# Attention-guard path of the node phase: placement of the per-node score-column matmuls on the tensor engine, and the semaphore used for the global-maximum copy

A Trainium2 kernel in raw Bass, reviewed for correctness before it was run.

## The reference

~~~python
import numpy as np
import jax
import jax.numpy as jnp
def _softmax(x, axis=-1):
    return jax.nn.softmax(x, axis=axis)
def _gelu(x):
    return jax.nn.gelu(x, approximate=True)
def _silu(x):
    return jax.nn.silu(x)
def _sigmoid(x):
    return jax.nn.sigmoid(x)
def _layernorm(x, axis=-1, eps=1e-05):
    m = jnp.mean(x, axis=axis, keepdims=True)
    v = jnp.var(x, axis=axis, keepdims=True)
    return (x - m) / jnp.sqrt(v + eps)
def _scatter_add(tgt, idx, src, axis=0):
    return tgt.at[idx].add(src)
def _segment_sum(src, seg, n):
    return jax.ops.segment_sum(src, seg, n)
kernel_name = 'mk_gnn_resnorm_d2_gnn_r32_6052f0'
def setup_inputs(seed: int=0):
    np.random.seed(seed)
    _w = jnp.asarray
    def _rec_inputs():
        import jax
        import jax.numpy as jnp
        _gk = jax.random.key(seed)
        x = -0.0006008 + 1.001 * jax.random.normal(jax.random.fold_in(_gk, 1), (3125, 128), jnp.float32)
        _s = jax.random.randint(jax.random.fold_in(_gk, 2), (50000,), 0, 3125, jnp.int32)
        _d = jax.random.randint(jax.random.fold_in(_gk, 3), (50000,), 0, 3125, jnp.int32)
        _loop = jnp.arange(3125, dtype=jnp.int32)
        src = jnp.concatenate([_s, _d, _loop])
        dst = jnp.concatenate([_d, _s, _loop])
        _o = jnp.argsort(dst, stable=True)
        src = src[_o]
        dst = dst[_o]
        edge_attr_20 = jax.random.uniform(jax.random.fold_in(_gk, 12), (103125, 20), jnp.float32, 0.0, 1)
        edge_weight = jax.random.uniform(jax.random.fold_in(_gk, 14), (103125,), jnp.float32, 0.0, 0.999998)
        return (x, src, dst, edge_attr_20, edge_weight)
    x, src, dst, edge_attr_20, edge_weight = _rec_inputs()
    def _L0_gnn_setup():
        import jax, jax.numpy as jnp
        import numpy as np
        N_ATOMS = 625
        N_PAIRS = 20000
        N_BASIS = 128
        N_FILTERS = 128
        N_RBF = 20
        def ssp(v):
            return jax.nn.softplus(v) - jnp.log(2.0)
        key = jax.random.key(seed)
        ks = jax.random.split(key, 16)
        s = 0.05
        return {'x': jax.random.normal(ks[0], (N_ATOMS, N_BASIS), dtype=jnp.float32), 'f_ij': jax.random.uniform(ks[1], (N_PAIRS, N_RBF), dtype=jnp.float32), 'rcut_ij': jax.random.uniform(ks[2], (N_PAIRS,), dtype=jnp.float32), 'idx_i': jax.random.randint(ks[3], (N_PAIRS,), 0, N_ATOMS), 'idx_j': jax.random.randint(ks[4], (N_PAIRS,), 0, N_ATOMS), 'W_in': jax.random.normal(ks[5], (N_BASIS, N_FILTERS), dtype=jnp.float32) * s, 'b_in': jnp.zeros((N_FILTERS,), dtype=jnp.float32), 'Wf1': jax.random.normal(ks[6], (N_RBF, N_FILTERS), dtype=jnp.float32) * s, 'bf1': jnp.zeros((N_FILTERS,), dtype=jnp.float32), 'Wf2': jax.random.normal(ks[7], (N_FILTERS, N_FILTERS), dtype=jnp.float32) * s, 'bf2': jnp.zeros((N_FILTERS,), dtype=jnp.float32), 'Wo1': jax.random.normal(ks[8], (N_FILTERS, N_BASIS), dtype=jnp.float32) * s, 'bo1': jnp.zeros((N_BASIS,), dtype=jnp.float32), 'Wo2': jax.random.normal(ks[9], (N_BASIS, N_BASIS), dtype=jnp.float32) * s, 'bo2': jnp.zeros((N_BASIS,), dtype=jnp.float32)}
    _L0_gnn_all = _L0_gnn_setup()
    _L0_gnn_in = {k: v for k, v in _L0_gnn_all.items() if k in ('W_in', 'b_in', 'Wf1', 'bf1', 'Wf2', 'bf2', 'Wo1', 'bo1', 'Wo2', 'bo2')}
    del _L0_gnn_all
    def _L1_gnn_setup():
        import jax, jax.numpy as jnp
        import numpy as np
        N_NODES = 50000
        N_EDGES = 50000
        DIM = 128
        SLOPE = 0.2
        key = jax.random.key(seed)
        ks = jax.random.split(key, 9)
        indices = jax.random.randint(ks[0], (2, N_EDGES), 0, N_NODES)
        features = jax.random.normal(ks[1], (N_NODES, DIM), dtype=jnp.float32)
        W1_w = jax.random.normal(ks[2], (DIM, DIM), dtype=jnp.float32) * 0.05
        W1_b = jax.random.normal(ks[3], (DIM,), dtype=jnp.float32) * 0.05
        W2_w = jax.random.normal(ks[4], (DIM, DIM), dtype=jnp.float32) * 0.05
        W2_b = jax.random.normal(ks[5], (DIM,), dtype=jnp.float32) * 0.05
        Watt_w = jax.random.normal(ks[6], (DIM, DIM), dtype=jnp.float32) * 0.05
        Watt_b = jax.random.normal(ks[7], (DIM,), dtype=jnp.float32) * 0.05
        a = jax.random.normal(ks[8], (2 * DIM, 1), dtype=jnp.float32) * 0.05
        return {'indices': indices, 'features': features, 'num_nodes': N_NODES, 'W1_w': W1_w, 'W1_b': W1_b, 'W2_w': W2_w, 'W2_b': W2_b, 'Watt_w': Watt_w, 'Watt_b': Watt_b, 'a': a}
    _L1_gnn_all = _L1_gnn_setup()
    _L1_gnn_in = {k: v for k, v in _L1_gnn_all.items() if k in ('W1_w', 'W1_b', 'W2_w', 'W2_b', 'Watt_w', 'Watt_b', 'a')}
    del _L1_gnn_all
    return {'x': x, 'src': src, 'dst': dst, 'edge_attr_20': edge_attr_20, 'edge_weight': edge_weight, 'L0_gnn_W_in': _L0_gnn_in['W_in'], 'L0_gnn_b_in': _L0_gnn_in['b_in'], 'L0_gnn_Wf1': _L0_gnn_in['Wf1'], 'L0_gnn_bf1': _L0_gnn_in['bf1'], 'L0_gnn_Wf2': _L0_gnn_in['Wf2'], 'L0_gnn_bf2': _L0_gnn_in['bf2'], 'L0_gnn_Wo1': _L0_gnn_in['Wo1'], 'L0_gnn_bo1': _L0_gnn_in['bo1'], 'L0_gnn_Wo2': _L0_gnn_in['Wo2'], 'L0_gnn_bo2': _L0_gnn_in['bo2'], 'L1_gnn_W1_w': _L1_gnn_in['W1_w'], 'L1_gnn_W1_b': _L1_gnn_in['W1_b'], 'L1_gnn_W2_w': _L1_gnn_in['W2_w'], 'L1_gnn_W2_b': _L1_gnn_in['W2_b'], 'L1_gnn_Watt_w': _L1_gnn_in['Watt_w'], 'L1_gnn_Watt_b': _L1_gnn_in['Watt_b'], 'L1_gnn_a': _L1_gnn_in['a']}
def reference(x, src, dst, edge_attr_20, edge_weight, L0_gnn_W_in, L0_gnn_b_in, L0_gnn_Wf1, L0_gnn_bf1, L0_gnn_Wf2, L0_gnn_bf2, L0_gnn_Wo1, L0_gnn_bo1, L0_gnn_Wo2, L0_gnn_bo2, L1_gnn_W1_w, L1_gnn_W1_b, L1_gnn_W2_w, L1_gnn_W2_b, L1_gnn_Watt_w, L1_gnn_Watt_b, L1_gnn_a):
    import jax
    import jax.numpy as jnp
    def _L0_gnn_ref(x, f_ij, rcut_ij, idx_i, idx_j, W_in, b_in, Wf1, bf1, Wf2, bf2, Wo1, bo1, Wo2, bo2):
        import jax, jax.numpy as jnp
        import numpy as np
        N_ATOMS = 625
        N_PAIRS = 20000
        N_BASIS = 128
        N_FILTERS = 128
        N_RBF = 20
        def ssp(v):
            return jax.nn.softplus(v) - jnp.log(2.0)
        n_atoms = x.shape[0]
        h = x @ W_in + b_in
        Wij = ssp(f_ij @ Wf1 + bf1) @ Wf2 + bf2
        Wij = Wij * rcut_ij[:, None]
        x_ij = h[idx_j] * Wij
        agg = jax.ops.segment_sum(x_ij, idx_i, num_segments=n_atoms)
        out = ssp(agg @ Wo1 + bo1) @ Wo2 + bo2
        return out
    def _L1_gnn_ref(indices, features, num_nodes, W1_w, W1_b, W2_w, W2_b, Watt_w, Watt_b, a):
        import jax, jax.numpy as jnp
        import numpy as np
        N_NODES = 50000
        N_EDGES = 50000
        DIM = 128
        SLOPE = 0.2
        src, dst = (indices[0], indices[1])
        d = W1_w.shape[1]
        h_att = features @ Watt_w + Watt_b
        a1, a2 = (a[:d], a[d:])
        e = jax.nn.leaky_relu(h_att[src] @ a1 + h_att[dst] @ a2, SLOPE)
        e = e - jnp.max(e)
        exp_e = jnp.exp(e)
        denom = jax.ops.segment_sum(exp_e, dst, num_segments=num_nodes)
        alpha = exp_e / (denom[dst] + 1e-09)
        h_msg = features @ W1_w + W1_b
        weighted = h_msg[src] * alpha
        h_neigh = jax.ops.segment_sum(weighted, dst, num_segments=num_nodes)
        h_self = features
        sum_h = h_self + h_neigh
        prod_h = h_self * h_neigh
        return jax.nn.leaky_relu(sum_h + prod_h @ W2_w + W2_b, SLOPE)
    edge_index = jnp.stack([src, dst])
    x = _layernorm(x + _L0_gnn_ref(x, edge_attr_20, edge_weight, src, dst, L0_gnn_W_in, L0_gnn_b_in, L0_gnn_Wf1, L0_gnn_bf1, L0_gnn_Wf2, L0_gnn_bf2, L0_gnn_Wo1, L0_gnn_bo1, L0_gnn_Wo2, L0_gnn_bo2), axis=-1)
    x = _layernorm(x + _L1_gnn_ref(edge_index, x, 3125, L1_gnn_W1_w, L1_gnn_W1_b, L1_gnn_W2_w, L1_gnn_W2_b, L1_gnn_Watt_w, L1_gnn_Watt_b, L1_gnn_a), axis=-1)
    return x
_drawn_inputs = setup_inputs
def setup_inputs(seed=0):
    import zlib
    import numpy as np
    out = dict(_drawn_inputs(seed))
    spreads = {'L0_gnn_b_in': (0.0, 0.275),
     'L0_gnn_bf1': (0.0, 0.768),
     'L0_gnn_bf2': (0.0, 0.41),
     'L0_gnn_bo1': (0.0, 2.0),
     'L0_gnn_bo2': (0.0, 0.8)}
    factors = {'edge_attr_20': 8.0,
     'edge_weight': 3.139,
     'L0_gnn_Wf1': 4.096,
     'L0_gnn_Wf2': 3.863,
     'L1_gnn_Watt_w': 4.788,
     'L1_gnn_Watt_b': 200.0,
     'L1_gnn_a': 4.962}
    for name, (base, spread) in spreads.items():
        noise = np.random.default_rng([zlib.crc32(name.encode()), seed]).standard_normal(out[name].shape)
        drawn = base * np.exp(spread * noise) if base else spread * noise
        out[name] = jnp.asarray(drawn.astype(out[name].dtype))
    for name, factor in factors.items():
        out[name] = (out[name] * factor).astype(out[name].dtype)
    return out
~~~

## The kernel before

This version passed the check below.

Parts that the change does not touch are left out, as marked.

~~~python
import math
from contextlib import ExitStack
import concourse.bass as bass
from concourse import mybir
F32 = mybir.dt.float32
BF16 = mybir.dt.bfloat16
I32 = mybir.dt.int32
I16 = mybir.dt.int16
U8 = mybir.dt.uint8
ALU = mybir.AluOpType
ACT = mybir.ActivationFunctionType
AX = mybir.AxisListType.X
P = 128
N, D = 3125, 128
NB = -(-N // P)
NP = NB * P
CB = 5
NC = NB // CB
CN = CB * P
Q = 126
QN = NB * Q
CQ = CB * Q
E, RBF = 103125, 20
WG = 1024
NG = -(-E // WG)
EP = NG * WG
NT = EP // P
HALF = 512
TQ = HALF // P
TG = WG // P
PAD_DST = 4095
MR = D + 2
W = 6
KT = 3
NK = QN // W
NPAIR = NK * KT
NKT = Q // W
TP = NKT * KT
GB = 3
GP = GB * KT
KW = NB * W
OR = 2
YARD = 17536
SC = 7
TGR = NKT // GB
MAXP = -(-SC * P // KT) - 1
CS_HIGH, CS_LOW, CS_RUN, CS_UNDER, CS_BELOW, CS_PASSES = 9, 10, 11, 13, 14, 19
ROUND = 12582912.0
HG = 5
HB = NB // HG
WN = 42
NWIN = -(-NP // WN)
RW = D + 1
GS = (0, 21, 42, 60, 70, 80, 87, 94, NG)
NS = len(GS) - 1
KS = (8, 8, 7, 4, 4, 3, 3, 3)
LOOPS = [(max(0, (GS[s] * WG * N // E - 16) // P), min(NB, (GS[s + 1] * WG * N // E + 16) // P + 1)) for s in range(NS)]
KF = [[KS[s] + (LOOPS[s][0] <= w < LOOPS[s][1]) for w in range(NB)] for s in range(NS)]
KM = max(KS) + 1
SEG = [g * TG for g in GS]
TS = [SEG[s + 1] - SEG[s] for s in range(NS)]
TB = -(-NT // P)
RB = (0, 32, *range(P, NT, P), NT)
NRB = len(RB) - 1
OBS = [-(-NB // (512 // (RB[b + 1] - RB[b]))) for b in range(NRB)]
R2 = 32 + NB
RMAX = 24
NH = NG * 2
XR = 4
BR = 8
QT, QT_LATE = 7, 10
LATE = 2 * NG - 14
LAG = 8
LEAD = 5
LN2 = 0.6931471805599453
EPS = 1e-5
SLOPE = 0.2
LOW = -1e30
HEAD = 60.0
LN_GUARD = math.log(1e-9)
CR = 4
EARLY = 7
def build(nc, a, out):
    ctx = ExitStack()
    with ctx:
        def sb(name, shape, dt=F32):
            return ctx.enter_context(nc.sbuf_tensor(name, shape, dt))
        def sem(name):
            return ctx.enter_context(nc.semaphore(name))
        def sems(name, n):
            return [sem(f"{name}{k}") for k in range(n)]
        def dram(name, shape, dt=F32):
            return nc.dram_tensor(name, shape, dt).ap()
# ... lines 94 to 103 left out
        ps_v = ctx.enter_context(nc.psum_tensor("ps_v", [P, 2, 512], F32))
        ps_wh = ctx.enter_context(nc.psum_tensor("ps_wh", [P, 2, 2, 512], F32))
        ps_d = ctx.enter_context(nc.psum_tensor("ps_d", [P, 2, 512], F32))
        ps_all = [ps_wh[:, k // 2, k % 2, :] for k in range(4)] + [ps_d[:, 0, :], ps_d[:, 1, :], ps_v[:, 0, :]]
        ps_v_flat = ps_v[:, :, :].rearrange("p a n -> p (a n)")
        ps_d_flat = ps_d[:, :, :].rearrange("p a n -> p (a n)")
        ident = sb("ident", [P, P])
# ... lines 111 to 144 left out
        def held(name, shape, dt=F32):
            return edges.enter_context(nc.sbuf_tensor(name, shape, dt))
# ... lines 147 to 318 left out
        with ExitStack() as prep:
            def tmp(name, shape, dt=F32):
                return prep.enter_context(nc.sbuf_tensor(name, shape, dt))
# ... lines 322 to 340 left out
            RK_PREP = 13
# ... lines 342 to 414 left out
            CONST_LOADS = [
# ... lines 416 to 493 left out
            def _(pe):
# ... lines 495 to 563 left out
                for j in range(2):
                    nc.tensor.matmul(ps_v[:, j, :], wf1[:], f_t[:, 0, j * HALF:(j + 1) * HALF], start=True,
                                     stop=True).then_inc(v_done, 1)
            @block.vector
# ... lines 568 to 717 left out
        with ExitStack() as conv:
            def tmp(name, shape, dt=F32):
                return conv.enter_context(nc.sbuf_tensor(name, shape, dt))
# ... lines 721 to 780 left out
            WINDOWS = [(s, w) for s in range(NS) for w in range(NB)]
            SETS, LAST_SET, FIRST_HALF = [], [], []
# ... lines 783 to 802 left out
            SET_AT = {k: m for m, (k, _) in enumerate(SETS)}
            HALVES = k
            NEEDED = [max(FIRST_HALF[n] - LEAD, SETS[LAST_SET[n - BR]][0] if n >= BR else 0) for n in range(len(WINDOWS))]
# ... lines 806 to 811 left out
            RANKED = [(b, k) for b in range(1, NRB) for k in range(OBS[b])]
            RANK_FROM = 1
            RK_ALL = RK_PREP + 8
            R_FROM = 24
            P_FROM = R_FROM + 16
            C_FROM = P_FROM + 10
            C_LAST = NH - 12
            BANKS = [(0, 7), (7, 14), (14, 21), (21, 25)]
            NGR = NB * TGR
# ... lines 821 to 1013 left out
            def _(pe):
                n_win = value(pe, ctrl[0:1, NG:NG + 1], NWIN, 1)
                def hidden(j, rows):
                    return nc.tensor.matmul(ps_v[:, j, :], wf1[:], rows, start=True, stop=True)
                def bias(j):
                    nc.tensor.matmul(ps_wh[:, j, 0, :], ones3[:], cf3[:], start=True, stop=False, skip_group_check=True)
# ... lines 1020 to 1195 left out
            def _(act):
                n_win = value(act, ctrl[0:1, NG:NG + 1], NWIN, 1)
                def softplus(n, j, early=0):
                    act.wait_ge(v_done, n + early)
                    need(act, log_done, n - 1)
                    nc.scalar.activation(sp_abs[:], ps_v[:, j, :], ACT.Abs).then_inc(abs_done, 1)
                    act.wait_ge(abs_done, n)
                    nc.scalar.activation(sp_abs[:], sp_abs[:], ACT.Exp, scale=-1.0).then_inc(exp_done, 1)
# ... lines 1204 to 1298 left out
            def _(dve):
# ... lines 1300 to 1304 left out
                def rectified(j):
                    return nc.vector.scalar_tensor_tensor(filt[:, j, :], ps_v[:, j, :], 0.0, sp_log[:, j, :], ALU.max,
                                                          ALU.add)
                def product(j, r):
# ... lines 1309 to 1710 left out
        with ExitStack() as nodes:
            def tmp(name, shape, dt=F32):
                return nodes.enter_context(nc.sbuf_tensor(name, shape, dt))
# ... lines 1714 to 1725 left out
            s2_low = tmp("s2_low", [P, 1])
            low_less = tmp("low_less", [P, 1])
            low_gate = tmp("low_gate", [P, 1])
            s1_top = tmp("s1_top", [P, 1])
            s1_all = tmp("s1_all", [1, 1])
            gate_top = tmp("gate_top", [P, 1])
            s1_bias = tmp("s1_bias", [P, 1])
            s2_bias = tmp("s2_bias", [P, 1])
            part_bias = tmp("part_bias", [P, 1])
            eps_part = tmp("eps_part", [P, 1])
            best = tmp("best", [P, NB])
            none_low = tmp("none_low", [P, NB])
            raised = tmp("raised", [P, NB])
            cand = tmp("cand", [P, NB])
            cand_max = tmp("cand_max", [P, 1])
            all_max = tmp("all_max", [1, 1])
            top_e = tmp("top_e", [P, 1])
            top_bent = tmp("top_bent", [P, 1])
            eps_bias = tmp("eps_bias", [P, 1])
            eps_raw = tmp("eps_raw", [Q, NB])
            eps_col = tmp("eps_col", [Q, NB])
            c_in = tmp("c_in", [P, CR, CB, HG, Q])
            raw = tmp("raw", [Q, NC - 2, CB, D + 1])
            denom = tmp("denom", [Q, CB])
            inv = tmp("inv", [Q, CB])
            neigh = tmp("neigh", [Q, CB, D])
            prod = tmp("prod", [P, CQ])
            total = tmp("total", [P, CQ])
            sloped = tmp("sloped", [Q, CB, D])
            steep = tmp("steep", [Q, CB, D])
            y = x1[0:Q, :, :]
            x_in = sem("x_node_in")
            mask_in = sems("mask_in", 2)
            c2_mm = sem("c2_mm")
            c2_sb = sem("c2_sb")
            x_c2 = sem("x_c2")
            o1_mm = sem("o1_mm")
            o1_abs = sem("o1_abs")
            o1_exp = sem("o1_exp")
            o1_log = sem("o1_log")
            o1_pos = sem("o1_pos")
            o1_sp = sem("o1_sp")
            z_mm = sem("z_mm")
            z_sum = sem("z_sum")
            stat_done = sem("stat_done")
            aggr_done = sem("aggr_done")
            var_done = sem("var_done")
            std_done = sem("std_done")
            rstd_done = sem("rstd_done")
            x1_done = sem("x1_done")
            xt_mm = sem("xt_mm")
            xt_done = sem("xt_done")
            xt_zero = sem("xt_zero")
            s2_mm = sem("s2_mm")
            s2_done = sem("s2_done")
            msg_mm = sem("msg_mm")
            msg_done = sem("msg_done")
            gm = sem("gm")
            linked_done = sem("linked_done")
            turned = sem("turned")
            top_here = sem("top_here")
            spread = sem("spread")
            parts_done = sem("parts_done")
            gates_done = sem("gates_done")
            msg_scaled = sem("msg_scaled")
            s2_cols = sem("s2_cols")
            eps_made = sem("eps_made")
            c_here = sems("c_here", CR)
            w_done = sem("w_done")
            a_used = sem("a_used")
            raw_done = sem("raw_done")
            den_done = sem("den_done")
            inv_done = sem("inv_done")
            neigh_done = sem("neigh_done")
            nt_mm = sem("nt_mm")
            mix_done = sem("mix_done")
            y_mm = sem("y_mm")
            slope_done = sem("slope_done")
            steep_done = sem("steep_done")
            y_done = sem("y_done")
            norm_done = sem("norm_done")
            stored = sem("stored")
            UNITS = [(c, h) for c in range(NC) for h in range(HB)]
            PARTS = [slice(0, NC - 2), slice(NC - 2, NC - 1), slice(NC - 1, NC)]
            KEPT = NC - 2
            HOPS = 3
            TOP_AT = NB - EARLY - HOPS
            FROM = TOP_AT + 3
            AVERAGE_AT = {FROM: 0, FROM + 1: 1, FROM + 2: 2, FROM + 4: 3}
            MIX_AT = {FROM + 1: 0, FROM + 2: 1, FROM + 3: 2, FROM + 5: 3}
            FINISH_AT = {FROM + 2: 0, FROM + 3: 1, FROM + 4: 2, FROM + 6: 3}
            GM_S1, GM_MAX, GM_EPS = 4, 12, 15
            def rows_of(k):
                return slice(PARTS[k].start * CB, PARTS[k].stop * CB)
            def num(c, b, n):
                return ps_wh[0:Q, c % 2, b // 3, b % 3 * MR:b % 3 * MR + n]
            def sums_of(c, k):
                n = (3, 2)[k]
                return ps_wh[0:Q, c % 2, k, 0:n * MR].rearrange("p (b m) -> p b m", m=MR)[:, :, 0:D + 1]
            def z_flat(c):
                return (ps_v_flat, ps_d_flat)[c % 2]
            def turn_flat(c):
                return (ps_v_flat, ps_wh[:, 1, :, :].rearrange("p a n -> p (a n)"))[c % 2]
            block = nodes.enter_context(nc.Block())
            @block.sync
            def _(sp):
                def load_mask(g):
                    if g >= 2:
                        sp.wait_ge(linked_done, (g - 1) * HG)
                    sp.dma_start(mask[:, g % 2, :, :, :],
                                 m_tab[:, :, g * HG:(g + 1) * HG, :].rearrange("t p h n -> p t h n")).then_inc(
                                     mask_in[g % 2], 16)
                def load_counts(n):
                    c, h = UNITS[n]
                    if n >= CR:
                        sp.wait_ge(a_used, n - CR + 1)
                    sp.dma_start(c_in[:, n % CR, :, :, :],
                                 c_tab[c * CB:(c + 1) * CB, :, h * HG:(h + 1) * HG, :].rearrange("t p h n -> p t h n")
                                 ).then_inc(c_here[n % CR], 16)
                sp.dma_start(x1[0:Q, :, :], a["x_rows"][0:QN, :].rearrange("(b p) d -> p b d", p=Q)).then_inc(x_in, 16)
                masks = 2
                for g in range(masks):
                    load_mask(g)
                for n in range(len(UNITS)):
                    while n >= CR and masks < HB and (masks - 1) * HG <= EARLY + HOPS + n - CR:
                        load_mask(masks)
                        masks += 1
                    load_counts(n)
                assert masks == HB
                whole = N // Q
                for c in range(NC):
                    sp.wait_ge(norm_done, c + 1)
                    n = min(CB, whole - c * CB)
                    sp.dma_start(out[c * CQ:c * CQ + n * Q, :].rearrange("(b p) d -> p b d", p=Q),
                                 y[:, c * CB:c * CB + n, :]).then_inc(stored, 16)
                sp.dma_start(out[whole * Q:N, :], y[0:N - whole * Q, whole, :]).then_inc(stored, 16)
                sp.wait_ge(stored, (NC + 1) * 16)
            @block.gpsimd
            def _(pool):
                nc.gpsimd.memset(x1_t[:, QN:NP], 0.0).then_inc(xt_zero, 1)
                pool.wait_ge(x_in, 16)
                pool.wait_ge(c2_sb, 1)
                for c in range(NC):
                    xs = x1[0:Q, c * CB:(c + 1) * CB, :]
                    nc.gpsimd.tensor_tensor(xs, xs, c2_b[0:Q, :].unsqueeze(1).to_broadcast([Q, CB, D]),
                                            ALU.add).then_inc(x_c2, 1)
            @block.tensor
            def _(pe):
                def o1(c):
                    if c >= 2:
                        pe.wait_ge(o1_pos, c - 1)
                    for k in range(2):
# ... lines 1878 to 1897 left out
                    mm.then_inc(xt_mm, 1)
                def s2(c):
                    pe.wait_ge(xt_done, c + 1)
                    need(pe, s2_done, c)
                    for k in range(2):
                        mm = nc.tensor.matmul(ps_d[:, k, 0:CQ // 2], wa2b[:],
                                              x1_t[:, c * CQ + k * (CQ // 2):c * CQ + (k + 1) * (CQ // 2)],
                                              start=True, stop=True)
                    mm.then_inc(s2_mm, 1)
                def message(c):
                    need(pe, msg_done, c)
                    for b in range(CB):
                        o = ps_wh[:, 0, b // 3, b % 3 * MR:(b % 3 + 1) * MR]
                        nc.tensor.matmul(o, x1_t[:, (c * CB + b) * P:(c * CB + b + 1) * P], w1x[:], start=True,
                                         stop=False)
                        mm = nc.tensor.matmul(o, ones_row[:, 0:P], b1x[:], start=False, stop=True)
                    mm.then_inc(msg_mm, 1)
                def turn_tops(column, ready):
                    pe.wait_ge(gm, ready)
                    nc.tensor.matmul(ps_v[0:1, 0, 0:P], column, ident[:], start=True, stop=True).then_inc(turned, 1)
                def spread_top(top, ready):
                    pe.wait_ge(gm, ready)
                    nc.tensor.matmul(ps_v[:, 1, 0:1], ones_row[:, 0:P], top, start=True, stop=True).then_inc(spread, 1)
                def score_columns():
                    for t in range(NB):
                        mm = nc.tensor.matmul(ps_d[0:Q, 1, 256 + t:257 + t], x1_t[:, t * Q:(t + 1) * Q], wa2b[:, 0:1],
                                              start=True, stop=True)
                    mm.then_inc(s2_cols, 1)
                def turn_back(c):
                    pe.wait_ge(neigh_done, c + 1)
                    need(pe, mix_done, c * 2)
                    for b in range(CB):
                        mm = nc.tensor.matmul(ps_v_flat[:, b * P:b * P + Q], neigh[:, b, :], ident[0:Q, 0:Q], start=True,
                                              stop=True)
                    mm.then_inc(nt_mm, 1)
                def output(c):
                    pe.wait_ge(mix_done, c * 2 + 1)
                    need(pe, steep_done, c)
                    for b in range(CB):
                        nc.tensor.matmul(ps_d_flat[0:Q, b * P:(b + 1) * P], prod[:, b * Q:(b + 1) * Q], w2[:],
                                         start=b % 4 == 0, stop=False, skip_group_check=True)
                    pe.wait_ge(mix_done, c * 2 + 2)
                    for b in range(CB):
                        mm = nc.tensor.matmul(ps_d_flat[0:Q, b * P:(b + 1) * P], total[:, b * Q:(b + 1) * Q], ident[:],
                                              start=False, stop=True, skip_group_check=True)
                    mm.then_inc(y_mm, 1)
                nc.tensor.matmul(ps_d[:, 0, 0:D], ones_row[:, 0:P], c2row[:], start=True, stop=True).then_inc(c2_mm, 1)
                o1(0)
                for c in range(NC):
                    if c + 1 < NC:
                        o1(c + 1)
                    z(c)
                turn(0)
                for c in range(NC):
                    if c + 1 < NC:
                        turn(c + 1)
                    s2(c)
                pe.wait_ge(xt_zero, 1)
                for c in range(NC):
                    message(c)
                turn_tops(s1_top[:], GM_S1)
                spread_top(s1_all[:], GM_S1 + 1)
                for n, (c, h) in enumerate(UNITS):
                    if c == 0:
                        pe.wait_ge(msg_scaled, (h + 1) * HG)
                    if h == 0 and c >= 2:
                        pe.wait_ge(raw_done, c - 1)
                    for k in range(HG):
                        pe.wait_ge(w_done, n * HG + k + 1)
                        for b in range(CB):
                            mm = nc.tensor.matmul(num(c, b, D + 1), c_in[:, n % CR, b, k, :], msg_sb[:, h * HG + k, 0:D + 1],
                                                  start=h == 0 and k == 0 and b % 3 == 0, stop=h == HB - 1 and k == HG - 1,
                                                  skip_group_check=True)
                    mm.then_inc(a_used, 1)
                    if n == 3:
                        score_columns()
                    if n == TOP_AT:
                        turn_tops(cand_max[:], GM_MAX)
                    if n == TOP_AT + 1:
                        spread_top(all_max[:], GM_MAX + 1)
                    if n in MIX_AT:
                        output(MIX_AT[n])
                    if n in AVERAGE_AT:
                        turn_back(AVERAGE_AT[n])
                turn_back(NC - 1)
                output(NC - 1)
            @block.scalar
            def _(act):
                def gate_chunk(c):
                    nc.scalar.activation(gates[:, c * CQ:(c + 1) * CQ], s2_b[:, c * CQ:(c + 1) * CQ], ACT.Exp,
                                         bias=s2_bias[:, 0:1], scale=SLOPE - 1.0).then_inc(gates_done, 1)
                def keep(c):
                    act.wait_ge(a_used, (c + 1) * HB)
                    nc.scalar.activation(raw[:, c, 0:3, :], sums_of(c, 0), ACT.Copy)
                    nc.scalar.activation(raw[:, c, 3:CB, :], sums_of(c, 1), ACT.Copy).then_inc(raw_done, 1)
                def divided(c):
                    act.wait_ge(inv_done, c + 1)
                    need(act, nt_mm, c)
                    for b in range(CB):
                        o = raw[:, c, b, 0:D] if c < KEPT else num(c, b, D)
                        ins = nc.scalar.activation(neigh[:, b, :], o, ACT.Copy, scale=inv[:, b:b + 1])
                    ins.then_inc(neigh_done, 1)
                def slope(c):
                    act.wait_ge(y_mm, c + 1)
                    need(act, steep_done, c)
                    nc.scalar.activation(sloped[:, :, :], ps_d_flat[0:Q, 0:CB * P].rearrange("p (b d) -> p b d", d=D),
                                         ACT.Copy, scale=SLOPE).then_inc(slope_done, 1)
                def deviation(k):
                    act.wait_ge(var_done, NC + PARTS[k].stop)
                    r = rows_of(k)
                    nc.scalar.activation(ln_std[0:Q, r], ln_var[0:Q, r], ACT.Sqrt).then_inc(std_done, 1)
                act.wait_ge(c2_mm, 1)
                nc.scalar.activation(c2_b[:], ps_d[:, 0, 0:D], ACT.Copy).then_inc(c2_sb, 1)
                for c in range(NC):
                    act.wait_ge(o1_mm, c + 1)
                    need(act, o1_log, c)
                    nc.scalar.activation(n_abs[:, :, :], ps_wh[:, c % 2, :, 0:CQ // 2], ACT.Abs,
                                         bias=bo1[:, 0:1]).then_inc(o1_abs, 1)
                    act.wait_ge(o1_abs, c + 1)
                    nc.scalar.activation(n_exp[:, :, :], n_abs[:, :, :], ACT.Exp, scale=-1.0).then_inc(o1_exp, 1)
                    act.wait_ge(o1_exp, c + 1)
                    if c >= 2:
                        act.wait_ge(o1_sp, c - 1)
                    nc.scalar.activation(n_log[:, c % 2, :, :], n_exp[:, :, :], ACT.Ln, bias=1.0).then_inc(o1_log, 1)
                act.wait_ge(var_done, NC)
                nc.scalar.activation(ln_std[0:Q, :], ln_var[0:Q, :], ACT.Sqrt).then_inc(std_done, 1)
                for c in range(NC):
                    act.wait_ge(xt_mm, c + 1)
                    nc.scalar.activation(x1_t[:, c * CQ:(c + 1) * CQ].rearrange("p (b n) -> p b n", n=Q),
                                         slots(turn_flat(c), P, Q), ACT.Copy).then_inc(xt_done, 1)
                for c in range(NC):
                    act.wait_ge(msg_mm, c + 1)
                    nc.scalar.activation(msg_sb[:, c * CB:c * CB + 3, :].rearrange("p b d -> p (b d)"),
                                         ps_wh[:, 0, 0, 0:3 * MR], ACT.Copy)
                    nc.scalar.activation(msg_sb[:, c * CB + 3:(c + 1) * CB, :].rearrange("p b d -> p (b d)"),
                                         ps_wh[:, 0, 1, 0:2 * MR], ACT.Copy).then_inc(msg_done, 1)
                act.wait_ge(gm, GM_S1 + 4)
                nc.scalar.activation(s1_gate[:], msg_sb[:, :, MR - 1], ACT.Exp, bias=s1_bias[:, 0:1],
                                     scale=1.0 - SLOPE).then_inc(parts_done, 1)
# ... lines 2037 to 2047 left out
                act.wait_ge(s2_cols, 1)
                act.wait_ge(gm, GM_EPS)
                nc.scalar.activation(eps_raw[:], ps_d[0:Q, 1, 256:256 + NB], ACT.Exp, bias=eps_bias[0:Q, 0:1],
                                     scale=-1.0).then_inc(eps_made, 1)
# ... lines 2052 to 2062 left out
            def _(dve):
# ... lines 2064 to 2085 left out
                    nc.vector.tensor_tensor(n_sp[:, c % 2, :].rearrange("p (k n) -> p k n", k=2), n_pos[:, c % 2, :, :],
                                            n_log[:, c % 2, :, :], ALU.add).then_inc(o1_sp, 1)
                    if c:
                        rows(c - 1)
                rows(NC - 1)
                dve.wait_ge(std_done, 1)
                nc.vector.reciprocal(ln_rstd[0:Q, :], ln_std[0:Q, :]).then_inc(rstd_done, 1)
                dve.wait_ge(rstd_done, 1)
                for c in range(NC + 2):
                    if c < NC:
                        for b in range(CB):
                            k = c * CB + b
                            ins = nc.vector.tensor_scalar(x1[0:Q, k, :], x1[0:Q, k, :], ln_mean[0:Q, k:k + 1],
                                                          ln_rstd[0:Q, k:k + 1], ALU.subtract, ALU.mult)
                        ins.then_inc(x1_done, 1)
                    if c >= 2:
                        dve.wait_ge(s2_mm, c - 1)
                        nc.vector.tensor_reduce(s2_lows[:, c - 2, :], ps_d[:, :, 0:CQ // 2], AX, ALU.min)
                        nc.vector.tensor_copy(s2_b[:, (c - 2) * CQ:(c - 1) * CQ].rearrange("p (k n) -> p k n", k=2),
                                              ps_d[:, :, 0:CQ // 2]).then_inc(s2_done, 1)
                done = [0]
                def link(ins):
                    done[0] += 1
                    ins.then_inc(gm, 1)
                    dve.wait_ge(gm, done[0])
                def masked_best(h):
                    if h % HG == 0:
                        dve.wait_ge(mask_in[h // HG % 2], (h // HG // 2 + 1) * 16)
                    if h >= 2:
                        dve.wait_ge(linked_done, h - 1)
                    nc.vector.tensor_tensor_reduce(linked[:, h % 2, :].rearrange("p (t n) -> p t n", n=Q),
                                                   mask[:, h // HG % 2, :, h % HG, :],
                                                   s2_b.rearrange("p (t n) -> p t n", n=Q), 1.0, 0.0, ALU.mult,
                                                   ALU.max, best[:, h:h + 1]).then_inc(linked_done, 1)
                def weights(n):
                    c, h = UNITS[n]
                    if n == 0:
                        dve.wait_ge(parts_done, 1)
                    if h == 0:
                        dve.wait_ge(gates_done, c + 1)
                    dve.wait_ge(c_here[n % CR], (n // CR + 1) * 16)
                    for k in range(HG):
                        counts_here = c_in[:, n % CR, :, k, :]
                        nc.vector.scalar_tensor_tensor(counts_here,
                                                       gates[:, c * CQ:(c + 1) * CQ].rearrange("p (t n) -> p t n", n=Q),
                                                       s1_gate[:, h * HG + k:h * HG + k + 1], counts_here, ALU.max,
                                                       ALU.mult).then_inc(w_done, 1)
                def candidates():
                    dve.wait_ge(linked_done, NB)
                    nc.vector.tensor_scalar(none_low[:], best[:], 0.5, LOW, ALU.is_lt, ALU.mult)
                    link(nc.vector.scalar_tensor_tensor(raised[:], best[:], low_less[:, 0:1], msg_sb[:, :, MR - 1], ALU.add,
                                                        ALU.add))
                    link(nc.vector.tensor_tensor(cand[:], raised[:], none_low[:], ALU.add))
                    link(nc.vector.tensor_reduce(cand_max[:], cand[:], AX, ALU.max))
                    assert done[0] == GM_MAX
                def largest():
                    dve.wait_ge(turned, 2)
                    link(nc.vector.tensor_reduce(all_max[:], ps_v[0:1, 0, 0:P], AX, ALU.max))
                def guard_bias():
                    dve.wait_ge(spread, 2)
                    nc.vector.tensor_copy(top_e[:], ps_v[:, 1, 0:1]).then_inc(top_here, 1)
                    dve.wait_ge(top_here, 1)
                    link(nc.vector.scalar_tensor_tensor(top_bent[:], top_e[:], SLOPE, top_e[:], ALU.mult, ALU.max))
                    link(nc.vector.tensor_tensor(eps_bias[:], top_bent[:], eps_part[:], ALU.add))
                    assert done[0] == GM_EPS
                def guard():
                    dve.wait_ge(eps_made, 1)
                    nc.vector.tensor_scalar(eps_col[:], eps_raw[:], 1e-37, 1e37, ALU.max, ALU.min).then_inc(eps_made, 1)
                    dve.wait_ge(eps_made, 2)
                def average(c):
                    eps = eps_col[:, c * CB:(c + 1) * CB]
                    need(dve, inv_done, c)
                    if c < KEPT:
                        dve.wait_ge(raw_done, c + 1)
                        ins = nc.vector.tensor_tensor(denom[:], raw[:, c, :, D], eps, ALU.add)
                    else:
                        dve.wait_ge(a_used, (c + 1) * HB)
                        for k, n in ((0, 3), (1, 2)):
                            ins = nc.vector.tensor_tensor(denom[:, k * 3:k * 3 + n], sums_of(c, k)[:, :, D],
                                                          eps[:, k * 3:k * 3 + n], ALU.add)
                    ins.then_inc(den_done, 1)
                    dve.wait_ge(den_done, c + 1)
                    need(dve, neigh_done, c)
                    nc.vector.reciprocal(inv[:], denom[:]).then_inc(inv_done, 1)
                def mix(c):
                    dve.wait_ge(nt_mm, c + 1)
                    need(dve, y_mm, c)
                    x = x1_t[:, c * CQ:(c + 1) * CQ].rearrange("p (b n) -> p b n", n=Q)
                    nc.vector.tensor_tensor(prod[:].rearrange("p (b n) -> p b n", n=Q), slots(ps_v_flat, P, Q), x,
                                            ALU.mult).then_inc(mix_done, 1)
                    nc.vector.scalar_tensor_tensor(total[:].rearrange("p (b n) -> p b n", n=Q), slots(ps_v_flat, P, Q),
                                                   b2[:, 0:1], x, ALU.add, ALU.add).then_inc(mix_done, 1)
                def finish_rows(c):
                    dve.wait_ge(slope_done, c + 1)
                    need(dve, y_done, c)
                    nc.vector.tensor_tensor(steep[:, :, :], ps_d_flat[0:Q, 0:CB * P].rearrange("p (b d) -> p b d", d=D),
                                            sloped[:, :, :], ALU.max).then_inc(steep_done, 1)
                    dve.wait_ge(steep_done, c + 1)
                    nc.vector.tensor_tensor(y[:, c * CB:(c + 1) * CB, :], steep[:, :, :],
                                            x1[0:Q, c * CB:(c + 1) * CB, :], ALU.add).then_inc(y_done, 1)
                    dve.wait_ge(y_done, c + 1)
                    stats(dve, y, st, mv, c, stat_done, aggr_done, NC).then_inc(var_done, 1)
                def normal(k):
                    dve.wait_ge(std_done, k + 2)
                    r = rows_of(k)
                    nc.vector.reciprocal(ln_rstd[0:Q, r], ln_std[0:Q, r]).then_inc(rstd_done, 1)
                    dve.wait_ge(rstd_done, k + 2)
                    for c in range(PARTS[k].start, PARTS[k].stop):
                        for b in range(c * CB, (c + 1) * CB):
                            ins = nc.vector.tensor_scalar(y[:, b, :], y[:, b, :], ln_mean[0:Q, b:b + 1],
                                                          ln_rstd[0:Q, b:b + 1], ALU.subtract, ALU.mult)
                        ins.then_inc(norm_done, 1)
                dve.wait_ge(s2_done, NC)
                link(nc.vector.tensor_reduce(s2_low[:], s2_lows[:, :, :].rearrange("p c k -> p (c k)"), AX, ALU.min))
                nc.vector.tensor_scalar(low_less[:], s2_low[:], -1.0, None, ALU.add)
                link(nc.vector.tensor_scalar(low_gate[:], s2_low[:], SLOPE - 1.0, None, ALU.mult))
                link(nc.vector.tensor_scalar(s2_b, s2_b, s2_low[:, 0:1], 1.0, ALU.subtract, ALU.add))
                for h in range(EARLY):
                    masked_best(h)
                dve.wait_ge(msg_done, NC)
                link(nc.vector.tensor_reduce(s1_top[:], msg_sb[:, :, MR - 1], AX, ALU.max))
                assert done[0] == GM_S1
                masked_best(EARLY)
                dve.wait_ge(turned, 1)
                link(nc.vector.tensor_reduce(s1_all[:], ps_v[0:1, 0, 0:P], AX, ALU.max))
                masked_best(EARLY + 1)
                dve.wait_ge(spread, 1)
                nc.vector.tensor_scalar(part_bias[:], ps_v[:, 1, 0:1], -SLOPE, None, ALU.mult)
                link(nc.vector.scalar_tensor_tensor(gate_top[:], ps_v[:, 1, 0:1], 1.0 - SLOPE, low_gate[:], ALU.mult,
                                                    ALU.max))
                link(nc.vector.tensor_scalar(s1_bias[:], gate_top[:], -1.0, HEAD, ALU.mult, ALU.add))
                link(nc.vector.scalar_tensor_tensor(s2_bias[:], low_gate[:], 1.0 - SLOPE, s1_bias[:], ALU.add, ALU.add))
                assert done[0] == GM_S1 + 4
                link(nc.vector.scalar_tensor_tensor(eps_part[:], part_bias[:], LN_GUARD, s1_bias[:], ALU.add, ALU.add))
                masked_best(EARLY + 2)
# ... lines 2221 to 2244 left out
def kernel(**inputs):
# ... lines 2246 to 2271 left out
    args = {k: nc.dram_tensor("in_" + k, v.shape, mybir.dt.from_np(v.dtype), kind="ExternalInput").ap()
            for k, v in arrays.items()}
    out = nc.dram_tensor("out", (N, D), F32, kind="ExternalOutput").ap()
# ... lines 2275 to 2277 left out
~~~

## The change

The guard term of the softmax denominator needs the destination scores as columns (`eps_raw`) and the bent global maximum. The change issues the 25 small score-column matmuls right after the `message(c)` loop, ahead of the aggregation units, so they no longer interrupt the unit stream after unit 3. It also drops the single-use semaphore `top_here` and counts the copy into `top_e` on the running `gm` chain, so `GM_EPS` rises from 15 to 16.

~~~diff
--- before.py
+++ after.py
@@ -1782,9 +1782,8 @@
             msg_done = sem("msg_done")
             gm = sem("gm")
             linked_done = sem("linked_done")
             turned = sem("turned")
-            top_here = sem("top_here")
             spread = sem("spread")
             parts_done = sem("parts_done")
             gates_done = sem("gates_done")
             msg_scaled = sem("msg_scaled")
@@ -1813,9 +1812,9 @@
             FROM = TOP_AT + 3
             AVERAGE_AT = {FROM: 0, FROM + 1: 1, FROM + 2: 2, FROM + 4: 3}
             MIX_AT = {FROM + 1: 0, FROM + 2: 1, FROM + 3: 2, FROM + 5: 3}
             FINISH_AT = {FROM + 2: 0, FROM + 3: 1, FROM + 4: 2, FROM + 6: 3}
-            GM_S1, GM_MAX, GM_EPS = 4, 12, 15
+            GM_S1, GM_MAX, GM_EPS = 4, 12, 16
             def rows_of(k):
                 return slice(PARTS[k].start * CB, PARTS[k].stop * CB)
             def num(c, b, n):
                 return ps_wh[0:Q, c % 2, b // 3, b % 3 * MR:b % 3 * MR + n]
@@ -1954,8 +1953,9 @@
                     s2(c)
                 pe.wait_ge(xt_zero, 1)
                 for c in range(NC):
                     message(c)
+                score_columns()
                 turn_tops(s1_top[:], GM_S1)
                 spread_top(s1_all[:], GM_S1 + 1)
                 for n, (c, h) in enumerate(UNITS):
                     if c == 0:
@@ -1968,10 +1968,8 @@
                             mm = nc.tensor.matmul(num(c, b, D + 1), c_in[:, n % CR, b, k, :], msg_sb[:, h * HG + k, 0:D + 1],
                                                   start=h == 0 and k == 0 and b % 3 == 0, stop=h == HB - 1 and k == HG - 1,
                                                   skip_group_check=True)
                     mm.then_inc(a_used, 1)
-                    if n == 3:
-                        score_columns()
                     if n == TOP_AT:
                         turn_tops(cand_max[:], GM_MAX)
                     if n == TOP_AT + 1:
                         spread_top(all_max[:], GM_MAX + 1)
@@ -2142,10 +2140,9 @@
                     dve.wait_ge(turned, 2)
                     link(nc.vector.tensor_reduce(all_max[:], ps_v[0:1, 0, 0:P], AX, ALU.max))
                 def guard_bias():
                     dve.wait_ge(spread, 2)
-                    nc.vector.tensor_copy(top_e[:], ps_v[:, 1, 0:1]).then_inc(top_here, 1)
-                    dve.wait_ge(top_here, 1)
+                    link(nc.vector.tensor_copy(top_e[:], ps_v[:, 1, 0:1]))
                     link(nc.vector.scalar_tensor_tensor(top_bent[:], top_e[:], SLOPE, top_e[:], ALU.mult, ALU.max))
                     link(nc.vector.tensor_tensor(eps_bias[:], top_bent[:], eps_part[:], ALU.add))
                     assert done[0] == GM_EPS
                 def guard():
~~~

## The check

The check is the build for the chip, then a run in the instruction-level simulator with its race detector on. The run must end, and the outputs must be finite and agree with the reference within bounds. The ways it can end:

A. it passes
B. a data race: two accesses to the same memory (SBUF, PSUM or DRAM) that nothing orders, a PSUM bank conflict among them
C. a semaphore race: a wait that different increments can meet, or an increment or clear that is not ordered with a wait and can change what the wait sees
D. deadlock or hang: instructions wait on each other for ever, whether the build finds the cycle, the simulator stops, or the run times out
E. NaN or inf turns up in an output or on the way
F. wrong values: finite, but they differ from the reference by more than the check allows
G. a read of memory that was never written or still holds another tile's data, or an access out of bounds
H. the build refuses the kernel: no space, an operand or instruction that the hardware rules do not allow, or a check of the builder such as low-precision accumulation
I. the chip stops the program with an error

## The review, before the run

**The `gm` chain.** The links in order are:
- `s2_low`, `low_gate`, `s2_b` and `s1_top` reach 4 (`GM_S1`).
- `s1_all`, `gate_top`, `s1_bias` and `s2_bias` reach 8 (`GM_S1 + 4`), and `eps_part` makes 9.
- The three in `candidates` reach 12 (`GM_MAX`), and `all_max` makes 13.
- `top_e`, `top_bent` and `eps_bias` make 14, 15 and 16.

`assert done[0] == GM_EPS` holds with 16. ScalarE's `act.wait_ge(gm, GM_EPS)` therefore still waits for `eps_bias`. `spread_top(all_max[:], GM_MAX + 1)` waits for 13, which is unchanged. All increments come from VectorE, each followed by its own wait, so no wait is ambiguous. `top_e` still completes before `top_bent` reads it. Safe.

**`score_columns` inputs.** It reads `x1_t[:, 0:3150]` and `wa2b`. `s2(4)` has already waited `xt_done` 5 on the same engine. Safe.

**`score_columns` output against its reader.** ScalarE reads `ps_d[0:Q, 1, 256:256 + NB]` after `s2_cols` and `gm`. `output(c)` uses 640 flat columns, so only columns 0–127 of bank 1. Its `start` clears bits, not data, so the columns survive the longer wait. Safe.

**`score_columns` output against the previous user of the bank.** This place deserves the least trust. `s2(c)` writes `ps_d[:, k, 0:CQ // 2]` for k = 0, 1. `CQ` is 630, so bank 1 is used in columns 0–314. The score columns are 256–280 on partitions 0–125, inside that range.

VectorE reads every chunk twice. It runs `tensor_reduce(s2_lows[:, c - 2, :], ps_d[:, :, 0:CQ // 2], ...)`, then the `tensor_copy` into `s2_b`, which increments `s2_done`. The last chunk is read in the loop's final trip (loop variable 6) and brings `s2_done` to 5.

TensorE's waits from the one on `s2_done` in `s2(4)` up to the new call are as follows:
- `s2(4)` executes `need(pe, s2_done, 4)`, which covers chunks 0–3 only.
- `pe.wait_ge(xt_zero, 1)` comes from a GpSimd memset.
- `message(c)` executes `need(pe, msg_done, c)`. `msg_done` comes from ScalarE, which waits only on `xt_mm` and `msg_mm`, both TensorE increments.

`x1_done`, used for the transposes, is raised for chunk 4 two trips before the chunk-4 score reads. None of these waits implies `s2_done` ≥ 5.

The first wait that would imply it is `pe.wait_ge(gm, ready)` in `turn_tops(s1_top[:], GM_S1)`. VectorE raises that `gm` only after `dve.wait_ge(s2_done, NC)`. The new `score_columns()` stands one line before that call. At the old place, after unit 3, TensorE had passed it and the `msg_scaled` waits.

So 25 matmul writes to bank 1 are unordered against VectorE's reduce and copy of chunk 4. They touch the same bytes and the same bank and quadrants. The Trainium skill's PSUM page says a TensorE write that meets a VectorE read in one bank and quadrant is a collision error. If the write won, elements 571–595 of chunk 4 in `s2_b` and its minimum would be wrong.

**Likely timing.** Five messages go through one `ps_wh` half with a ScalarE evacuation between them, while VectorE needs two passes over 630 columns. VectorE probably finishes first and the values would come out right. That is luck of timing, with no semaphore behind it, and the race detector looks for exactly this.

**Deadlock.** `score_columns` adds no wait, and the increment on `s2_cols` is unchanged. Safe.

**Build, shapes and numerics.** Matmul shapes and arithmetic are unchanged. The visible code has no remaining use of `top_here`.

Chances: A 6%, B 89%, C 1%, D 1%, E 0.5%, F 1.5%, G 0.5%, H 0.3%, I 0.2%.

Forecast: B

## The result

The version failed with a data race.

~~~text
PsumBankConflict: PSUM bank conflict (core 0): PE WRITE(ps_d) and the earlier DVE READ(ps_d) both use PSUM bank 7, partitions 0-31, and nothing orders them: the earlier instruction is DVE instruction #2002 and engine PE is only synchronized with DVE instructions through #2000. Two engines may not access one 2048-byte PSUM bank within the same 32-partition quadrant at the same time, reads included and whether or not their bytes overlap (here partitions 0-127 on DVE and 0-125 on PE): the bank is one single-ported RAM per partition and the hardware does not arbitrate. On trn2 the NEFF runs to completion and NRT reports TRAINIUM_NC_ERROR_TYPE_PSUM_COLLISION (NRT_EXEC_COMPLETED_WITH_ERR, code 1004), a colliding read can return corrupted data and a colliding Activation or DVE write is mostly dropped; measured for every pairing of a PE write, an Activation read or write and a DVE read or write in one block, clean across quadrants and across banks. Order the two with a semaphore wait, or put them on different banks. (neuron-cc's scheduler fences such pairs, in a pass concourse does not run; Tile serializes the accesses to each PSUM bank.)
Prior Instruction I-32945 : DVE TensorCopy out=[dt.float32@loan_set+2520:[[6400, 128], [1, 630]]] in=[dt.float32@ps_d_set:[[1024, 128], [512, 2], [1, 315]]]  update:S[s2_done]++1
Current Instruction I-31723 :  PE Matmult out=[dt.float32@ps_d_set+768:[[1024, 126], [1, 1]]] in=[dt.float32@wa2b_set:[[128, 128], [1, 1]], dt.float32@room_set+3200:[[6400, 128], [1, 126]]] start_tensor_calc=True stop_tensor_calc=True tile_size=(128, 128) tile_position=(0, 0) 
~~~

## The repair

A later version passed the same check. Against the failing version:

~~~diff
--- before.py
+++ after.py
@@ -70,18 +70,22 @@
 BR = 8
 QT, QT_LATE = 7, 10
 LATE = 2 * NG - 14
 LAG = 8
 LEAD = 5
 LN2 = 0.6931471805599453
 EPS = 1e-5
 SLOPE = 0.2
 LOW = -1e30
+HEAD = 60.0
+LN_GUARD = math.log(1e-9)
+CR = 4
+EARLY = 7
 HEAD = 60.0
 LN_GUARD = math.log(1e-9)
 CR = 4
 EARLY = 7
 def build(nc, a, out):
     ctx = ExitStack()
     with ctx:
         def sb(name, shape, dt=F32):
             return ctx.enter_context(nc.sbuf_tensor(name, shape, dt))
@@ -1948,18 +1952,19 @@
                     z(c)
                 turn(0)
                 for c in range(NC):
                     if c + 1 < NC:
                         turn(c + 1)
                     s2(c)
                 pe.wait_ge(xt_zero, 1)
                 for c in range(NC):
                     message(c)
+                pe.wait_ge(s2_done, NC)
                 score_columns()
                 turn_tops(s1_top[:], GM_S1)
                 spread_top(s1_all[:], GM_S1 + 1)
                 for n, (c, h) in enumerate(UNITS):
                     if c == 0:
                         pe.wait_ge(msg_scaled, (h + 1) * HG)
                     if h == 0 and c >= 2:
                         pe.wait_ge(raw_done, c - 1)
                     for k in range(HG):
~~~

## Which parts matter

Each of these was run through the same check:

- only the part of the repair at lines 79 to 79 (from `HEAD = 60.0`) of the failing version: failed with a data race, as before
- only the part of the repair at lines 1957 to 1957 (from `score_columns()`) of the failing version: passed the check

## Why

**The fault.** The moved call `score_columns()` now runs right after the `message(c)` loop. Its 25 matmuls write `ps_d[0:Q, 1, 256 + t:257 + t]`. The previous user of that bank is the score path: `s2(c)` writes `ps_d[:, k, 0:CQ // 2]`, which is columns 0–314 of each bank. VectorE then reads both banks with a `tensor_reduce` and with the `tensor_copy` into `s2_b` that ends in `.then_inc(s2_done, 1)`.

**What TensorE has waited for.** The last chunk is chunk 4, and its copy brings `s2_done` to 5. The last wait of TensorE on that semaphore is `need(pe, s2_done, c)` in `s2(4)`, which asks for 4 and covers chunks 0–3. After it come `pe.wait_ge(xt_zero, 1)`, raised by GpSimd, and `need(pe, msg_done, c)`, raised by ScalarE. Neither carries VectorE's reads of chunk 4. `xt_done` 5 reaches back at most to the normalisation of chunk 4, which VectorE issues two trips before it reads chunk 4's scores.

**The message.**
- The DVE copy writes `loan_set+2520`, and 4 · 630 = 2520, which fits the copy of chunk 4 (the place of `s2_b` in `loan_set` is left out).
- The matmul writes `ps_d_set+768`, and 768 = 512 + 256, so it is column 256 of the second bank, `t` = 0, the first score column.
- "only synchronized with DVE instructions through #2000" against #2002 fits a wait that stops short of the last chunk's reads.

**Why the old place held.** After unit 3, TensorE had already run `turn_tops(s1_top[:], GM_S1)`. That waits for `gm` 4, and VectorE starts the `gm` chain only after `dve.wait_ge(s2_done, NC)`. The move put the matmuls one line ahead of the wait that had ordered them.

**The repair.** The line `pe.wait_ge(s2_done, NC)` before `score_columns()` makes TensorE wait for the fifth copy. The copy follows the reduce on VectorE, so both reads of chunk 4 lie behind it. Run alone, this line passed the check.

It is a cure and does not merely quiet the checker: it adds the missing edge between the last reader and the next writer of the bank. It brings no cycle: `s2(4)` has already waited for chunk 3's copy, and after that copy the one wait VectorE meets before chunk 4's copy is for `s2_mm` 5, which TensorE raised in `s2(4)`.

The other part repeats the constants from `HEAD` to `EARLY` with the same values. Alone it failed with the race as before, and it has nothing to do with the fault. Folding `top_here` into `gm`, with `GM_EPS` at 16, stays in the passing version and is also unrelated. Calling `score_columns()` after `turn_tops(s1_top[:], GM_S1)` would give the order through `gm` as well (not run).

**Not settled.** The runs do not show how close the two accesses came in time, or whether any value was wrong. The body of `need` is left out; the message agrees with the reading used here.

## On a chip

It could do harm on a chip if the two accesses overlapped in time. The Trainium skill's PSUM page says a TensorE write meeting a VectorE read in one bank and quadrant raises a collision error (status 1004) and mostly gives the reader wrong data; here that reader fills `s2_b`. Whether they would really meet is not shown.

## The review in hindsight

The review was right. The deciding step was to list each wait of TensorE between `s2(4)` and the new call and to ask of each whether it implies `s2_done` ≥ 5. It also named the first wait that does, one line below the call, and the tool message shows the same chunk and the same first column.

One statement is loose. The review says ScalarE "waits only on `xt_mm` and `msg_mm`", yet `act.wait_ge(var_done, NC)` stands earlier in that program and is raised by VectorE. It comes before the normalisation, so it does not order the chunk-4 reads, but it should have been ruled out by name.

The damage was given for one case, that the write won: "elements 571–595 of chunk 4" and its minimum, which is right for that case. Those are the bytes the matmuls overwrite. By the PSUM page, a collision can also spoil reads of the bank and quadrant where the bytes do not overlap. The remark that VectorE probably finishes first rests on counts of work, with no times and no run.

## What to carry to other kernels

When a call moves earlier in one engine's program, list the waits it has jumped over and ask which of them ordered the previous readers of the PSUM bank it writes. A wait in a loop for trip c's predecessors leaves the last trip uncovered, so the first new writer after the loop needs a wait for the full count or another wait that implies it. Count by bank and quadrant, since a TensorE write and a VectorE read in one bank and quadrant conflict even at different columns.
